# A change to a kernel

A Trainium2 kernel in raw Bass. Each change is traced through the code before it is run; then its result is given, and at the end why.

## The reference

~~~python
import numpy as np
import jax
import jax.numpy as jnp
def _softmax(x, axis=-1):
    return jax.nn.softmax(x, axis=axis)
def _gelu(x):
    return jax.nn.gelu(x, approximate=True)
def _silu(x):
    return jax.nn.silu(x)
def _sigmoid(x):
    return jax.nn.sigmoid(x)
def _layernorm(x, axis=-1, eps=1e-05):
    m = jnp.mean(x, axis=axis, keepdims=True)
    v = jnp.var(x, axis=axis, keepdims=True)
    return (x - m) / jnp.sqrt(v + eps)
def _scatter_add(tgt, idx, src, axis=0):
    return tgt.at[idx].add(src)
def _segment_sum(src, seg, n):
    return jax.ops.segment_sum(src, seg, n)
kernel_name = 'mk_gnn_preln_d2_gnn_r32_376f50'
def setup_inputs(seed: int=0):
    np.random.seed(seed)
    _w = jnp.asarray
    def _rec_inputs():
        import jax
        import jax.numpy as jnp
        _gk = jax.random.key(seed)
        x = -0.0002653 + 1 * jax.random.normal(jax.random.fold_in(_gk, 1), (50000, 128), jnp.float32)
        src = jax.random.randint(jax.random.fold_in(_gk, 2), (25000,), 0, 50000, jnp.int32)
        dst = jax.random.randint(jax.random.fold_in(_gk, 3), (25000,), 0, 50000, jnp.int32)
        _o = jnp.argsort(dst, stable=True)
        src = src[_o]
        dst = dst[_o]
        edge_attr_64 = 0.000189758 + 1.00013 * jax.random.normal(jax.random.fold_in(_gk, 12), (25000, 64), jnp.float32)
        return (x, src, dst, edge_attr_64)
    x, src, dst, edge_attr_64 = _rec_inputs()
    def _L0_gnn_setup():
        import jax, jax.numpy as jnp
        import numpy as np
        N, E, D_IN, H, D = (170000, 37500, 128, 4, 32)
        NEG_SLOPE = 0.2
        key = jax.random.key(seed)
        ks = jax.random.split(key, 8)
        x = jax.random.normal(ks[0], (N, D_IN), dtype=jnp.float32)
        W_embed = jax.random.normal(ks[1], (D_IN, H * D), dtype=jnp.float32) * (2.0 / (D_IN + H * D)) ** 0.5
        a_src = jax.random.normal(ks[2], (H, D), dtype=jnp.float32) * (2.0 / (1 + H * D)) ** 0.5
        a_dst = jax.random.normal(ks[3], (H, D), dtype=jnp.float32) * (2.0 / (1 + H * D)) ** 0.5
        W_lin = jax.random.normal(ks[4], (D_IN, H * D), dtype=jnp.float32) * (2.0 / (D_IN + H * D)) ** 0.5
        bias = jnp.zeros((H * D,), dtype=jnp.float32)
        src = jax.random.randint(ks[5], (E,), 0, N, dtype=jnp.int32)
        dst = jax.random.randint(ks[6], (E,), 0, N, dtype=jnp.int32)
        return {'x': x, 'W_embed': W_embed, 'a_src': a_src, 'a_dst': a_dst, 'W_lin': W_lin, 'bias': bias, 'src': src, 'dst': dst}
    _L0_gnn_all = _L0_gnn_setup()
    _L0_gnn_in = {k: v for k, v in _L0_gnn_all.items() if k in ('W_embed', 'a_src', 'a_dst', 'W_lin', 'bias')}
    del _L0_gnn_all
    def _L1_gnn_setup():
        import jax, jax.numpy as jnp
        import numpy as np
        N = 50000
        E = 25000
        D = 128
        BOND = 64
        key = jax.random.key(seed)
        ks = jax.random.split(key, 8)
        h = jax.random.normal(ks[0], (N, D), dtype=jnp.float32)
        edge_index = jax.random.randint(ks[1], (2, E), 0, N, dtype=jnp.int64)
        bond_emb = jax.random.normal(ks[2], (E, BOND), dtype=jnp.float32)
        lim1 = 1.0 / np.sqrt(2 * D + BOND)
        W1 = jax.random.uniform(ks[3], (2 * D + BOND, D), minval=-lim1, maxval=lim1, dtype=jnp.float32)
        b1 = jnp.zeros((D,), dtype=jnp.float32)
        lim2 = 1.0 / np.sqrt(D)
        W2 = jax.random.uniform(ks[4], (D, D), minval=-lim2, maxval=lim2, dtype=jnp.float32)
        b2 = jnp.zeros((D,), dtype=jnp.float32)
        lim3 = 1.0 / np.sqrt(BOND)
        Wa = jax.random.uniform(ks[5], (BOND, 1), minval=-lim3, maxval=lim3, dtype=jnp.float32)
        ba = jnp.zeros((1,), dtype=jnp.float32)
        return {'h': h, 'edge_index': edge_index, 'bond_emb': bond_emb, 'W1': W1, 'b1': b1, 'W2': W2, 'b2': b2, 'Wa': Wa, 'ba': ba}
    _L1_gnn_all = _L1_gnn_setup()
    _L1_gnn_in = {k: v for k, v in _L1_gnn_all.items() if k in ('W1', 'b1', 'W2', 'b2', 'Wa', 'ba')}
    del _L1_gnn_all
    return {'x': x, 'src': src, 'dst': dst, 'edge_attr_64': edge_attr_64, 'L0_gnn_W_embed': _L0_gnn_in['W_embed'], 'L0_gnn_a_src': _L0_gnn_in['a_src'], 'L0_gnn_a_dst': _L0_gnn_in['a_dst'], 'L0_gnn_W_lin': _L0_gnn_in['W_lin'], 'L0_gnn_bias': _L0_gnn_in['bias'], 'L1_gnn_W1': _L1_gnn_in['W1'], 'L1_gnn_b1': _L1_gnn_in['b1'], 'L1_gnn_W2': _L1_gnn_in['W2'], 'L1_gnn_b2': _L1_gnn_in['b2'], 'L1_gnn_Wa': _L1_gnn_in['Wa'], 'L1_gnn_ba': _L1_gnn_in['ba']}
def reference(x, src, dst, edge_attr_64, L0_gnn_W_embed, L0_gnn_a_src, L0_gnn_a_dst, L0_gnn_W_lin, L0_gnn_bias, L1_gnn_W1, L1_gnn_b1, L1_gnn_W2, L1_gnn_b2, L1_gnn_Wa, L1_gnn_ba):
    import jax
    import jax.numpy as jnp
    def _L0_gnn_ref(x, W_embed, a_src, a_dst, W_lin, bias, src, dst):
        import jax, jax.numpy as jnp
        import numpy as np
        N, E, D_IN, H, D = (170000, 37500, 128, 4, 32)
        NEG_SLOPE = 0.2
        n = x.shape[0]
        h = (x @ W_embed).reshape(n, H, D)
        dot_src = jnp.einsum('nhd,hd->nh', h, a_src)
        dot_dst = jnp.einsum('nhd,hd->nh', h, a_dst)
        z = dot_src[src] + dot_dst[dst]
        logit = jnp.where(z >= 0, z, NEG_SLOPE * z)
        m = jax.ops.segment_max(logit, dst, num_segments=n)
        e = jnp.exp(logit - m[dst])
        denom = jax.ops.segment_sum(e, dst, num_segments=n)
        prob = e / denom[dst]
        msg = h[src] * prob[:, :, None]
        out = jax.ops.segment_sum(msg, dst, num_segments=n)
        out = out.reshape(n, H * D)
        out = out + x @ W_lin
        out = out + bias[None, :]
        return out
    def _L1_gnn_ref(h, edge_index, bond_emb, W1, b1, W2, b2, Wa, ba):
        import jax, jax.numpy as jnp
        import numpy as np
        N = 50000
        E = 25000
        D = 128
        BOND = 64
        row, col = (edge_index[0], edge_index[1])
        bond_weights = jax.nn.sigmoid(bond_emb @ Wa + ba)
        messages = jnp.concatenate([h[row], h[col], bond_emb], axis=-1)
        messages = jax.nn.relu(messages @ W1 + b1) @ W2 + b2
        messages = messages * bond_weights
        h_new = jax.ops.segment_sum(messages, row, num_segments=h.shape[0])
        return h + h_new
    edge_index = jnp.stack([src, dst])
    h = jnp.maximum(_layernorm(x, axis=-1), 0.0)
    x = x + _L0_gnn_ref(h, L0_gnn_W_embed, L0_gnn_a_src, L0_gnn_a_dst, L0_gnn_W_lin, L0_gnn_bias, src, dst)
    h = jnp.maximum(_layernorm(x, axis=-1), 0.0)
    x = x + _L1_gnn_ref(h, edge_index, edge_attr_64, L1_gnn_W1, L1_gnn_b1, L1_gnn_W2, L1_gnn_b2, L1_gnn_Wa, L1_gnn_ba)
    return x
_drawn_inputs = setup_inputs
def setup_inputs(seed=0):
    import zlib
    import numpy as np
    out = dict(_drawn_inputs(seed))
    spreads = {'L0_gnn_bias': (0.0, 0.1), 'L1_gnn_b1': (0.0, 0.8), 'L1_gnn_b2': (0.0, 0.297)}
    factors = {'L0_gnn_a_src': 2.843, 'L0_gnn_a_dst': 8.0, 'L1_gnn_Wa': 4.585}
    for name, (base, spread) in spreads.items():
        noise = np.random.default_rng([zlib.crc32(name.encode()), seed]).standard_normal(out[name].shape)
        drawn = base * np.exp(spread * noise) if base else spread * noise
        out[name] = jnp.asarray(drawn.astype(out[name].dtype))
    for name, factor in factors.items():
        out[name] = (out[name] * factor).astype(out[name].dtype)
    return out
~~~

## The kernel

This version passes the check below. Parts that the changes do not touch are left out, as marked.

~~~python
from contextlib import ExitStack
import concourse.bass as bass
from concourse import mybir
F32 = mybir.dt.float32
BF16 = mybir.dt.bfloat16
I32 = mybir.dt.int32
U8 = mybir.dt.uint8
ALU = mybir.AluOpType
ACT = mybir.ActivationFunctionType
AX_X = mybir.AxisListType.X
P = 128
D = 128
# ... lines 13 to 16 left out
NODES_PER_IT = P * ROWS
# ... lines 18 to 20 left out
def gnn_program(nc, x, src, dst, bond, w_embed, a_src, a_dst, w_lin, bias0, w1, b1, w2, b2, wa, ba, out):
# ... lines 22 to 47 left out
    with ctx:
        def sb(name, shape, dt=F32):
            return ctx.enter_context(nc.sbuf_tensor(name, shape, dt))
        def sem(name):
            return ctx.enter_context(nc.semaphore(name))
        ps = [ctx.enter_context(nc.psum_tensor(f"bank{i}", [P, 512], F32)) for i in range(8)]
        G4 = COLS_PER_IT
# ... lines 55 to 58 left out
        BD = sb("BD", [P, COLS * BOND])
# ... lines 60 to 69 left out
        gsrc = gidx[:, :, 0]
        hidx = sb("hidx", [P, 1], I32)
        hashead = sb("hashead", [P, 1])
        Rw = R[:, :, :].rearrange("p t d -> p (t d)")
        key0 = sb("key0", [P, COLS])
        key1 = sb("key1", [P, COLS])
        nextf = sb("nextf", [P, 1])
        same = sb("same", [P, COLS + 1])
        edge_max = sb("edge_max", [P, 2, HEADS])
        same_all = same[:, :]
        nsame = same[:, 1:COLS + 1]
        same = same[:, 0:COLS]
        hmask = sb("hmask", [P, COLS])
        bwc = sb("bwc", [P, 2, COLS_PER_IT])
        zbc = sb("zbc", [P, 2, COLS_PER_IT])
        ZD = sb("ZD", [P, COLS, HEADS])
# ... lines 86 to 92 stand in the diff
        wes = sb("wes", [P, D + HEADS])
        wls = sb("wls", [P, D + HEADS])
        w1s = sb("w1s", [P, 3, D])
        w2s = BD[:, 12288:12288 + D]
        abr = BD[:, 11776:11776 + 2 * D].rearrange("p (k d) -> p k d", k=2)
        zeros = BD[:, 11520:11520 + 2 * D]
        wabr = BD[:, 12416:12416 + BOND]
        babr = sb("babr", [P, 1])
        b1c = sb("b1c", [P, 1])
        brow, rest = (BD[0:3, 8704 + n * 2 * D:8704 + (n + 1) * 2 * D].rearrange("p (n d) -> p n d", n=2) for n in range(2))
        high, mid = (BD[0:3, 9216 + n * D:9216 + (n + 1) * D].bitcast(BF16).rearrange("p (n d) -> p n d", n=2) for n in range(2))
        b3 = sb("b3", [3, 2, 512], BF16)
        on3 = sb("on3", [3, P], BF16)
        LN = 24
        st = sb("st", [P, 4, LN // 2, 6])
        std = sb("std", [P, 4, LN])
# ... lines 109 to 136 left out
        XA = [t.rearrange("p (g q d) -> p g q d", g=G4, q=4) for t in (Nf, Of, Rw, Xf)]
        ld_xn = [sem(f"l0_nodes{u}") for u in range(4)]
        ld_xe = [[sem(f"l0_gathered{u}{c}") for c in range(G4)] for u in range(4)]
        N0, N1, DST, SRC = range(4)
        def edge(it, g):
            return G4 * (it - AHEAD) + g
        def edge_gathers(pool, it, landed):
            for c in range(G4):
                if it >= AHEAD + 4:
                    pool.wait_ge(out_taken, G4 * (it - 4) + c + 1)
                for s in range(2):
                    pool.indirect_dma_start(XA[it % 4][:, c, SRC - s, :], None, x,
                                            bass.IndirectOffsetOnAxis(gidx[:, edge(it, c), s:s + 1], 0),
                                            bounds_check=None, oob_is_err=False).then_inc(landed[c], 16)
        def load_nodes(sp, it):
            sp.dma_start(XA[it % 4][:, :, 0:2, :].rearrange("p g q d -> p g (q d)"),
# ... lines 153 to 156 left out
        pads_set, tri_init, consts, zeroed, wchain = (sem(n) for n in (
            "pads_set", "tri_init", "consts", "zeroed", "wchain"))
# ... lines 159 to 163 left out
        def setup_sync(sp):
# ... lines 165 to 177 left out
            with sp.If(flag > 0):
                sp.dma_start(H[:, 0:E].bitcast(I32), dst.rearrange("(o e) -> o e", o=1).to_broadcast([P, E])).then_inc(ld_all, 16)
# ... lines 180 to 188 left out
        def setup_scalar(act):
# ... lines 190 to 194 left out
                              dst[FULL * COLS:FULL * COLS + 1].rearrange("(p j) -> p j", p=1)).then_inc(ld_idx, 16)
            act.dma_start(brow[:, 0, :], bias0.rearrange("(o c) -> o c", o=1).to_broadcast([3, D])).then_inc(ld_bias, 16)
            act.dma_start(brow[:, 1, :], b2.rearrange("(o c) -> o c", o=1).to_broadcast([3, D])).then_inc(ld_bias, 16)
            act.dma_start(wes[:, 0:D], w_embed).then_inc(ld_w, 16)
            act.dma_start(wls[:, 0:D], w_lin).then_inc(ld_w, 16)
            act.dma_start(abr[:, 0, :], a_src.rearrange("(o h) d -> o (h d)", o=1).to_broadcast([P, D])).then_inc(ld_w, 16)
            act.dma_start(abr[:, 1, :], a_dst.rearrange("(o h) d -> o (h d)", o=1).to_broadcast([P, D])).then_inc(ld_w, 16)
            act.dma_start(w1s[:, 0, :], w1[0:D, :]).then_inc(ld_w, 16)
            act.dma_start(w1s[:, 1, :], w1[D:2 * D, :]).then_inc(ld_w, 16)
            act.dma_start(w1s[0:BOND, 2, :], w1[2 * D:2 * D + BOND, :]).then_inc(ld_w, 16)
            act.dma_start(w2s[:, :], w2).then_inc(ld_w, 16)
            act.dma_start(wabr[:, :], wa.rearrange("c o -> o c").to_broadcast([P, BOND])).then_inc(ld_w, 16)
            act.dma_start(babr[:, :], ba.rearrange("(o c) -> o c", o=1).to_broadcast([P, 1])).then_inc(ld_w, 16)
            with nc.allow_non_contiguous_dma(reason="a bias per partition"):
                act.dma_start(b1c[:, :], b1.rearrange("(p o) -> p o", o=1)).then_inc(ld_w, 16)
# ... lines 210 to 217 stand in the diff
            nc.gpsimd.iota(spare[:, :], [[2 * P, G4]], base=2 * N + 1, channel_multiplier=2,
                           allow_small_or_imprecise_dtypes=True).then_inc(consts, 1)
            nc.gpsimd.iota(lane, [[1, COLS]], base=0, channel_multiplier=0,
                           allow_small_or_imprecise_dtypes=True).then_inc(lanes_set, 1)
            pool.wait_ge(ix_known, 1)
            edge_gathers(pool, AHEAD, [ld_xe[AHEAD % 4][c] for c in range(G4)])
            pool.wait_ge(order_known, 1)
            with pool.If(pool.value_load(unsorted[0:1, 0:1]) > 0):
                lim = pool.to_reg(P * COLS - 1)
                pool.wait_ge(ranks_ready, 1)
                pool.wait_ge(ld_unranked, 32)
                pool.wait_ge(bond_tail, 16)
                with pool.Fori(0, COLS) as j:
                    nc.gpsimd.tensor_copy(rank1[:, :], rank[:, bass.ds(j, 1)]).then_inc(rank_copied, 1)
                    nc.gpsimd.tensor_copy(pair1[:, :], pairs[:, bass.ds(j, 1), :].rearrange("p o s -> p (o s)")).then_inc(rank_copied, 1)
                    nc.gpsimd.tensor_copy(bond1[:, :], H[:, bass.ds(j * BOND, BOND)]).then_inc(rank_copied, 1)
                    pool.wait_ge(rank_copied, 3 * j + 3)
                    pool.sem_inc(rank_go, 1)
                    pool.indirect_dma_start(ranked, bass.IndirectOffsetOnAxis(rank1[:, 0:1], 0), pair1[:, :], None,
                                            bounds_check=lim, oob_is_err=True).then_inc(ranked_out, 16)
                    pool.indirect_dma_start(bonds, bass.IndirectOffsetOnAxis(rank1[:, 0:1], 0), bond1[:, :], None,
                                            bounds_check=lim, oob_is_err=True).then_inc(ranked_out, 16)
                    pool.wait_ge(ranked_out, 32 * j + 32)
                    pool.sem_inc(rank_go, 1)
                pool.wait_ge(ix_again, 1)
                for c in range(G4):
# ... lines 244 to 250 stand in the diff
            links = [0]
            def link(ins):
                links[0] += 1
                ins.then_inc(wchain, 1)
                dve.wait_ge(wchain, links[0])
            nc.vector.memset(key0i[:, :], PAD).then_inc(pads_set, 1)
            nc.vector.memset(key1i[:, :], PAD).then_inc(pads_set, 1)
            nc.vector.memset(nexti[:, :], PAD).then_inc(pads_set, 1)
            nc.vector.memset(zeros, 0.0).then_inc(zeroed, 1)
            nc.vector.memset(epsc[:, :], EPS)
            nc.vector.memset(on3[:, :], 1.0)
            nc.vector.memset(b3[:, :, :], 0.0).then_inc(pads_set, 1)
            nc.vector.memset(st[:, :, :, :], 0.0)
            nc.vector.memset(nsame[:, :], 0.0)
            link(nc.vector.memset(same[:, 0:1], 0.0))
            dve.wait_ge(ld_idx, 16 * 8)
            nc.vector.tensor_copy(key0[:, :], key0i[:, :])
            nc.vector.tensor_copy(key1[:, :], key1i[:, :])
            link(nc.vector.tensor_copy(nextf[:, :], nexti[:, :]))
            nc.vector.tensor_scalar(gidx[:, :, 0], key1[:, :], float(N - 1), None, ALU.min)
            nc.vector.tensor_scalar(gidx[:, :, 1], key0[:, :], float(N - 1), None, ALU.min).then_inc(ix_known, 1)
            nc.vector.tensor_tensor(falls[:, 0:COLS - 1], key0[:, 1:COLS], key0[:, 0:COLS - 1], ALU.is_lt)
# ... lines 273 to 279 stand in the diff
            nc.vector.tensor_scalar(brow, high, ident[0:3, 0:1], None, ALU.mult)
            link(nc.vector.tensor_tensor(rest, rest, mid, ALU.subtract))
            link(nc.vector.scalar_tensor_tensor(brow, mid, ident[0:3, 1:2], brow, ALU.mult, ALU.add))
            for layer in range(2):
                c = 3 + layer
                nc.vector.scalar_tensor_tensor(b3[:, layer, 0:c * D].rearrange("p (c d) -> p c d", d=D),
                                               rest[:, layer, :].unsqueeze(1).to_broadcast([3, c, D]), ident[0:3, 2:3],
                                               brow[:, layer, :].unsqueeze(1).to_broadcast([3, c, D]), ALU.mult, ALU.add
                                               ).then_inc(b_parts, 1)
            dve.wait_ge(summed, 1)
            nc.vector.tensor_scalar(unsorted[:, :], ps[0][:, 0:1], 1.0, None, ALU.min).then_inc(order_known, 1)
            dve.wait_ge(order_known, 1)
            with dve.If(dve.value_load(unsorted[0:1, 0:1]) > 0):
                chained = [0]
                def chain(ins):
                    chained[0] += 1
# ... lines 296 to 304 left out
                with dve.Fori(0, COLS) as j:
# ... lines 306 to 312 left out
                    for c in range(NCH):
                        keys = H[:, c * CH * COLS:(c + 1) * CH * COLS]
                        before = ltri[:, P + c * CH:P + (c + 1) * CH].rearrange("p (q o) -> p q o", o=1).to_broadcast([P, CH, COLS])
                        chain_j(nc.vector.scalar_tensor_tensor(hit, keys, k, ltri[:, 0:1].to_broadcast([P, CH * COLS]),
                                                               ALU.is_lt, ALU.mult, accum_out=count[:, c, bass.ds(j, 1)]))
                        chain_j(nc.vector.scalar_tensor_tensor(hit3, keys.rearrange("p (q j) -> p q j", j=COLS), k, before,
                                                               ALU.is_equal, ALU.mult, accum_out=count[:, NCH + c, bass.ds(j, 1)]))
                    chain_j(nc.vector.tensor_scalar(left, lane, lane[:, bass.ds(j, 1)], None, ALU.is_lt))
                    chain_j(nc.vector.scalar_tensor_tensor(hit[:, 0:COLS], key0[:, :], k, left, ALU.is_equal, ALU.mult,
                                                           accum_out=count[:, 2 * NCH, bass.ds(j, 1)]))
                chain_tail = base + per * COLS + 2
                nc.vector.tensor_reduce(left, count.rearrange("p n j -> p j n"), AX_X, ALU.add).then_inc(counted, 1)
                nc.vector.memset(H[96:P, TAIL * BOND:COLS * BOND], 0.0).then_inc(counted, 1)
                dve.wait_ge(counted, chain_tail)
                nc.vector.tensor_copy(rank, left).then_inc(ranks_ready, 1)
                dve.wait_ge(ld_ranked, 32)
                for t, res in ((nextf[:, :], nexti[:, :]), (key0[:, :], pairs[:, :, 0]), (key1[:, :], pairs[:, :, 1])):
                    last = nc.vector.tensor_copy(t, res)
                last.then_inc(counted, 1)
                dve.wait_ge(counted, chain_tail + 1)
                for c in range(G4):
                    dve.wait_ge(ld_xe[AHEAD % 4][c], 32)
# ... lines 335 to 341 stand in the diff
        sa, var = (Nf[:, n * 16:(n + 1) * 16].rearrange("p (u t) -> p u t", u=2) for n in range(2))
        sm, sc = Nf[:, 32:40], Nf[:, 40:48]
        def mean_of(slot):
            return st3[:, slot, :, 1]
        def spread_of(slot):
            return st3[:, slot, :, 2]
        def stats(tile_ap, t):
            return nc.vector.bn_stats(stc[:, t, :], tile_ap)
        def moments(link, par, lo, hi, done):
            link(nc.vector.tensor_tensor(sm[:, lo:hi], stc[:, lo:hi, 1], stc[:, lo:hi, 4], ALU.subtract))
            nc.vector.tensor_tensor(sa[:, par, lo:hi], stc[:, lo:hi, 1], stc[:, lo:hi, 4], ALU.add)
            nc.vector.tensor_tensor(sc[:, lo:hi], stc[:, lo:hi, 2], stc[:, lo:hi, 5], ALU.add)
            link(nc.vector.tensor_tensor(sm[:, lo:hi], sm[:, lo:hi], sm[:, lo:hi], ALU.mult))
            nc.vector.scalar_tensor_tensor(var[:, par, lo:hi], sm[:, lo:hi], D / 4.0, sc[:, lo:hi], ALU.mult, ALU.add).then_inc(done, 1)
        def scales(link, par, lo, hi, done):
            link(nc.vector.reciprocal(rstd[:, par, lo:hi], std[:, par, lo:hi]))
# ... lines 358 to 371 left out
        OT = [BD[:, u * 3072:(u + 1) * 3072].rearrange("p (g w) -> p g w", g=G4) for u in range(4)]
        st_o = [[sem(f"l0_stored{u}{half}") for half in range(2)] for u in range(4)]
        st_b = [sem(f"l0_spilled{u}") for u in range(4)]
        var_ready, std_ready, norm_ready, re_ready, rn_ready = (sem(n) for n in (
# ... lines 376 to 380 left out
        psT, psA, psB = ps[0:2], ps[2:4], ps[4:8]
# ... lines 382 to 384 left out
        def nodes(it):
            return 0 <= it < ITS
        def edges(it):
            return AHEAD <= it < STOP
        def ahead(it):
            return it < ITS
        def rows_turn(it):
            return ITS + (1, 2, 4)[it - ITS]
        def late_turn(it):
            return ITS + (3, 5, 6)[it - ITS]
# ... lines 395 to 401 left out
        def base_rows(u, g):
            return OT[u][:, g, 0:4 * D].rearrange("p (r s d) -> p r s d", r=2, s=2)[:, :, 1, :]
# ... lines 404 to 406 left out
        def rows_sync(sp, flag):
            def store(it, half):
                u = it % 4
                sp.wait_ge(rows_done, 2 * it + half + 1)
                rows = out[node0(it):node0(it) + NODES_PER_IT, :].rearrange("(p g r) w -> p g (r w)", g=G4, r=2)
                p0 = (NODES_PER_IT * ITS - N) // ROWS if it == ITS - 1 else 0
                for lo, hi in ((p0, 32), (32, P)) if p0 else ((0, P),):
                    sp.dma_start(rows[lo:hi, 2 * half:2 * half + 2, :], OT[u][lo:hi, 2 * half:2 * half + 2, 0:4 * D]
                                 ).then_inc(st_o[u][half], 16)
            for it in range(STOP):
                u = it % 4
                if nodes(it - 3):
                    store(it - 3, 1)
                if nodes(it - 2):
                    store(it - 2, 0)
                if edges(it) or nodes(it + 4):
                    sp.wait_ge(out_taken, G4 * (it + 1))
                if edges(it):
                    sp.dma_start(spill[:, edge(it, 0) * D:edge(it, G4) * D].rearrange("p (c d) -> p c d", c=G4),
                                 OT[u][:, :, 5 * D:6 * D]).then_inc(st_b[u], 16)
                if nodes(it + 4):
# ... lines 428 to 439 left out
        def rows_vector(dve):
            links = [0]
            def link(ins):
                links[0] += 1
                ins.then_inc(prepared, 1)
                dve.wait_ge(prepared, links[0])
            def measure(it, lo, hi):
                u, last = it % 4, None
                for pair in range(lo, hi):
                    g = pair // 2
                    if not (edges(it) if pair % 2 else nodes(it)):
                        continue
                    if pair == 0:
                        dve.wait_ge(ld_xn[u], 16 * (it // 4 + 1))
                    if pair % 2:
                        dve.wait_ge(ld_xe[u][g], 32 * edge_turns(it))
                    q = 2 * (pair % 2)
                    last = nc.vector.bn_stats(st[:, u, pair, :], XA[u][:, g, q:q + 2, :].rearrange("p q d -> p d q"))
                return last
# ... lines 459 to 468 stand in the diff
                                        ALU.mult, ALU.add).then_inc(re_ready, 1)
            def scales(u, lo, hi, turn):
                dve.wait_ge(std_ready, turn)
                nc.vector.reciprocal(rstd[:, u, lo:hi], std[:, u, lo:hi]).then_inc(vchain, 1)
                dve.wait_ge(vchain, turn)
                nc.vector.scalar_tensor_tensor(nmr[:, u, lo:hi], mean_of(u)[:, lo:hi], -1.0, rstd[:, u, lo:hi],
                                               ALU.mult, ALU.mult).then_inc(norm_ready, 1)
            def source_scales(it):
                nc.vector.tensor_copy(rsrc[:, edge(it, 0):edge(it, G4)], rstd[:, it % 4, SRC:16:4])
            def take(it, g):
                u = it % 4
                if nodes(it) and nodes(it - 4) and g % 2 == 0:
                    dve.wait_ge(st_o[u][g // 2], 16 * (it // 4))
                if edges(it - 4) and g == 0:
                    dve.wait_ge(st_b[u], 16 * edge_turns(it - 4))
                dve.wait_ge(mm_done, G4 * it + g + 1)
                lo, hi = 0 if nodes(it) else 2, 3 if edges(it) else 2
                b = psB[g]
                if edges(it):
                    nc.vector.tensor_copy(ZD[:, edge(it, g):edge(it, g) + 1, :], b[:, 3 * D:3 * D + HEADS].unsqueeze(1))
                nc.vector.tensor_tensor(OT[u][:, g, :].rearrange("p (r s d) -> p r s d", r=3, s=2)[:, lo:hi, 1, :],
                                        b[:, lo * D:hi * D].rearrange("p (r d) -> p r d", d=D), XA[u][:, g, lo:hi, :],
                                        ALU.add).then_inc(out_taken, 1)
            def add_rows(it, half):
                dve.wait_ge(h1_ready, 2 * it + half + 1)
                rows = OT[it % 4][:, 2 * half:2 * half + 2, 0:4 * D].rearrange("p g (r s d) -> p g r s d", r=2, s=2)
                nc.vector.tensor_tensor(rows[:, :, :, 1, :], rows[:, :, :, 1, :], rows[:, :, :, 0, :], ALU.add).then_inc(rows_done, 1)
            far = float(2 ** 20)
            e, off, hends = BD[:, 9760:9760 + COLS], BD[:, 9956:9956 + COLS], BD[:, 10240:10240 + COLS]
            def edge_ends():
                nc.vector.tensor_scalar(hmask[:, :], key0[:, :], key0[:, 0:1], None, ALU.is_equal)
                link(nc.vector.tensor_tensor(same[:, 1:COLS], key0[:, 1:COLS], key0[:, 0:COLS - 1], ALU.is_equal))
# ... lines 501 to 503 left out
            def scatter_rows():
                nc.vector.tensor_reduce(hashead[:, :], hends, AX_X, ALU.add)
                link(nc.vector.tensor_tensor(emask[:, :], e, hends, ALU.subtract))
# ... lines 507 to 522 left out
            rs4 = rsrc.unsqueeze(2).to_broadcast([P, COLS, HEADS])
# ... lines 524 to 556 left out
            def body(it):
                if it:
                    take(it - 1, G4 - 1)
                if edges(it):
                    scale_dst(it, 3)
                if nodes(it - 1):
                    last = measure_rows(it - 1, 3)
                    if not ahead(it + 2):
                        last.then_inc(var_ready, 1)
                if edges(it + 1) and not ahead(it + 1):
                    measure(it + 1, 4, 8).then_inc(var_ready, 1)
                if ahead(it + 1):
                    scales((it + 1) % 4, 0, LN if nodes(it - 2) else 16, it + 2)
                    if edges(it + 1):
                        source_scales(it + 1)
                elif it + 1 == ITS:
                    scales(ITS % 4, 16, LN, rows_turn(ITS))
                if ahead(it + 2):
                    measure(it + 2, 2, 5)
                logits(it, 0)
                take(it, 0)
                if it == 0:
                    edge_ends()
                if it == 1:
                    logit_weights()
                if it == 2:
# ... lines 583 to 591 stand in the diff
                if nodes(it):
                    measure_rows(it, 0)
                if nodes(it - 3):
                    add_rows(it - 3, 1)
                logits(it, 1)
                take(it, 1)
                if edges(it + 1):
                    if not ahead(it + 1):
                        if nodes(it - 1):
                            scales((it + 2) % 4, 16, LN, rows_turn(it + 2))
                        scales((it + 1) % 4, 0, 16, late_turn(it + 1))
                        source_scales(it + 1)
                        dve.wait_ge(norm_ready, late_turn(it + 1))
                        scale_dst(it + 1, 0)
                    scale_dst(it + 1, 1)
                if ahead(it + 2):
                    measure(it + 2, 5, 8).then_inc(var_ready, 1)
                if nodes(it):
# ... lines 610 to 616 left out
                if edges(it + 1):
                    scale_dst(it + 1, 2)
                if nodes(it):
                    measure_rows(it, 2)
                if ahead(it + 3):
                    measure(it + 3, 0, 2)
                if edges(it + 2) and not ahead(it + 2):
                    measure(it + 2, 0, 4)
                if nodes(it - 2):
                    add_rows(it - 2, 0)
                logits(it, 3)
            for n in range(2):
                measure(n, 0, 8).then_inc(var_ready, 1)
# ... lines 630 to 645 left out
            for n in range(2):
                hs = slice(2 * n, 2 * n + 2)
                nc.vector.tensor_tensor(Z[:, :, hs], Z[:, :, hs], run[:, :, hs], ALU.subtract).then_inc(s_shift, 1)
# ... lines 649 to 657 left out
        def rows_scalar(act):
            def take_h(it, g):
                act.wait_ge(mm_done, G4 * it + g + 1)
                nc.scalar.copy(H3[:, edge(it, g):edge(it, g) + 1, :], psA[g % 2][:, 0:HW].unsqueeze(1)).then_inc(h_taken, 1)
            def root(u, lo, hi, turn):
                act.wait_ge(var_ready, turn)
                nc.scalar.activation(std[:, u, lo:hi], spread_of(u)[:, lo:hi], ACT.Sqrt, bias=epsc[:, 0:1],
                                     scale=1.0 / D).then_inc(std_ready, 1)
            def scale_nodes(it, g):
                u = it % 4
                if g % 2 == 0 and nodes(it - 4):
                    act.wait_ge(st_o[u][g // 2], 16 * (it // 4))
                for r in range(2):
                    t = 4 * g + r
                    last = nc.scalar.activation(OT[u][:, g, 2 * r * D:(2 * r + 1) * D], XA[u][:, g, r, :], ACT.Identity,
                                                bias=nmr[:, u, t:t + 1], scale=rstd[:, u, t:t + 1])
                last.then_inc(rn_ready, 1)
            def normal_rows(it, g):
                u, slot = it % 4, (it + 3) % 4
                for r in range(2):
                    t = 16 + 2 * g + r
                    w = 2 * r * D
                    last = nc.scalar.activation(OT[u][:, g, w:w + D], OT[u][:, g, w + D:w + 2 * D], ACT.Relu,
# ... lines 681 to 683 left out
            def body(it):
                for g in range(G4):
# ... lines 686 to 688 left out
                    lo, hi = 0 if nodes(it) else 2 * D, 4 * D if edges(it) else 2 * D
                    nc.scalar.activation(TS[:, g % 2, lo:hi], psT[g % 2][:, lo:hi], ACT.Relu).then_inc(ts_ready, 1)
                    if g == 0 and edges(it - 1):
                        take_h(it - 1, G4 - 1)
                    if g and edges(it):
                        take_h(it, g - 1)
                    if g < 2 and nodes(it):
                        scale_nodes(it, g + 2)
                    if g >= 2 and nodes(it + 1):
                        scale_nodes(it + 1, g - 2)
                    if g == 0 and it + 1 < STOP:
                        act.wait_ge(norm_ready, it + 2 if ahead(it + 1) else rows_turn(it + 1))
                    if nodes(it - 2):
                        normal_rows(it - 2, g)
                    if g == 3 and ahead(it + 2):
                        root((it + 2) % 4, 0, LN if nodes(it - 1) else 16, it + 3)
                    if g == 3 and it + 2 == ITS:
                        root(ITS % 4, 16, LN, rows_turn(ITS))
                    if g == 1 and edges(it + 1) and not ahead(it + 1):
                        if nodes(it - 1):
                            root((it + 2) % 4, 16, LN, rows_turn(it + 2))
                        root((it + 1) % 4, 0, 16, late_turn(it + 1))
# ... lines 711 to 717 left out
                    act.wait_ge(dummy_rows, 16 * 4)
                    act.wait_ge(bond_tail, 16)
                body(it)
            take_h(STOP - 1, G4 - 1)
            nc.scalar.activation(std[:, 0, 0:1], epsc[:, :], ACT.Exp)
            for n in range(2):
                hs = slice(2 * n, 2 * n + 2)
                act.wait_ge(s_shift, n + 1)
                nc.scalar.activation(Z[:, :, hs], Z[:, :, hs], ACT.Exp).then_inc(s_exp, 1)
        def rows_tensor(pe):
            def flip(it, g):
                u = it % 4
                if edges(it):
                    pe.wait_ge(re_ready, edge(it, g) + 1)
                if nodes(it):
# ... lines 733 to 741 stand in the diff
                if it:
                    pe.wait_ge(out_taken, G4 * it + g - 3)
                if edges(it) and edge(it, g) >= 2:
                    pe.wait_ge(h_taken, edge(it, g) - 1)
                lo, hi = 0 if nodes(it) else 2 * D, 3 * D + HEADS if edges(it) else 2 * D
                nc.tensor.matmul(b[:, lo:hi], on3[:, :], b3[:, 0, lo:hi], start=True, stop=False, skip_group_check=True)
                pe.wait_ge(ts_ready, G4 * it + g + 1)
                if edges(it):
                    nc.tensor.matmul(a[:, 0:D + HEADS], t[:, SRC * D:(SRC + 1) * D], wes[:, :], start=True, stop=True, skip_group_check=True)
                if nodes(it):
                    for r in range(2):
                        last = nc.tensor.matmul(b[:, r * D:(r + 1) * D], t[:, r * D:(r + 1) * D], wls[:, 0:D],
                                                start=False, stop=r == 1 and not edges(it), skip_group_check=True)
                if edges(it):
                    last = nc.tensor.matmul(b[:, 2 * D:3 * D + HEADS], t[:, DST * D:(DST + 1) * D], wls[:, :],
                                            start=False, stop=True, skip_group_check=True)
# ... lines 758 to 782 left out
        (sc_x1, sc_var, sc_std, sc_norm, sc_h1, sc_rows, sc_chain, sc_carry, sc_heads, sc_tail, sc_tailrow) = (
            sem("sc_" + n) for n in ("x1", "var", "std", "norm", "h1", "rows", "chain", "carry", "heads",
# ... lines 785 to 819 left out
        def sums_vector(dve):
# ... lines 821 to 825 left out
            def body(it, u, k):
# ... lines 827 to 834 left out
                pv = Z[:, at, :].unsqueeze(3).to_broadcast([P, G4, HEADS, HD])
# ... lines 836 to 862 left out
                if before:
                    nc.vector.scalar_tensor_tensor(nmr[:, prev, 0:G4], mean_of(prev)[:, 0:G4], -1.0, rstd[:, prev, 0:G4],
                                                   ALU.mult, ALU.mult).then_inc(sc_norm, 1)
                if more:
                    mark(nc.vector.tensor_tensor(rec[:, 2 + par, :, :], rec[:, par, :, :],
                                                 rsrc[:, after].unsqueeze(2).to_broadcast([P, G4, HEADS]), ALU.mult))
# ... lines 869 to 892 left out
                    last = nc.vector.bn_stats(st[:, par, pair, :], RO4[u][:, 2 * pair:2 * pair + 2, D:W].rearrange("p c d -> p d c"))
                last.then_inc(sc_var, 1)
                if it == DOUBLED:
                    nc.vector.tensor_scalar(gsrc, gsrc, 2.0, None, ALU.mult).then_inc(sc_gathers, 1)
                if it == DOUBLED + 2:
                    first = blk(ROWED[-1]) * G4 + LANE
                    dve.wait_ge(sc_gathers, 1)
                    nc.vector.tensor_scalar(ocol[:, ::-1], gidx[:, first::G4 * SPAN, 0][:, 0:len(ROWED)], float(ROWB), None,
                                            ALU.mult).then_inc(sc_gathers, 1)
                if isinstance(it, int) and it == ITS - 4:
                    join_weights(base + STEPS)
                if isinstance(it, int) and it == ITS - 3:
                    weights()
            def join_weights(at):
                n = [at]
                def link(ins):
# ... lines 909 to 914 stand in the diff
                nc.vector.scalar_tensor_tensor(carry_mask, keyr[:, 0:P], key0[:, COLS - 1:COLS], utri[:, :], ALU.is_equal, ALU.mult
                                               ).then_inc(sc_masks, 1)
                nc.vector.tensor_scalar(m_h, keyr, key0[:, 0:1], None, ALU.is_equal)
                link(nc.vector.tensor_scalar(m_t, keyr, key0[:, COLS - 1:COLS], None, ALU.is_equal))
                nc.vector.tensor_scalar(p_h, m_h, -1.0, BIG, ALU.add, ALU.mult)
                link(nc.vector.tensor_scalar(p_t, m_t, -1.0, BIG, ALU.add, ALU.mult))
                dve.wait_ge(sc_ends, 1)
                for s, m in enumerate((p_h, p_t)):
                    for half in range(2):
                        last = nc.vector.tensor_tensor(work[:, s, :, half * P:(half + 1) * P],
                                                       ps[1 + half][:, :].rearrange("p (h q) -> p h q", q=P),
                                                       m[:, half * P:(half + 1) * P].unsqueeze(1).to_broadcast([P, HEADS, P]), ALU.add)
                link(last)
                for s in range(2):
                    last = nc.vector.tensor_reduce(tot[:, s, :], work[:, s, :, :], AX_X, ALU.max)
                link(last)
                nc.vector.tensor_tensor(drop[:, 0, :], edge_max[:, 0, :], tot[:, 0, :], ALU.subtract)
                nc.vector.tensor_tensor(drop[:, 1, :], edge_max[:, 1, :], tot[:, 1, :], ALU.subtract).then_inc(sc_drop, 1)
# ... lines 933 to 941 left out
            mark(nc.vector.tensor_tensor(rec[:, 3, :, :], rec[:, 1, :, :], rsrc[:, 0:G4].unsqueeze(2).to_broadcast([P, G4, HEADS]),
# ... lines 943 to 947 left out
            def link(ins):
                n[0] += 1
                ins.then_inc(sc_chain, 1)
                dve.wait_ge(sc_chain, n[0])
            heads3 = "p (h d) -> p h d"
            def per_head(v):
                return v.unsqueeze(2).to_broadcast([P, HEADS, HD])
# ... lines 955 to 959 left out
            nc.vector.scalar_tensor_tensor(nmr[:, 0, 0:G4], mean_of(0)[:, 0:G4], -1.0, rstd[:, 0, 0:G4],
# ... lines 961 to 984 left out
        def sums_tensor(pe):
# ... lines 986 to 988 left out
            for q in range(2):
                last = nc.tensor.transpose(ps[0][:, q * P:(q + 1) * P], key0[:, q * (COLS - 1):q * (COLS - 1) + 1].to_broadcast([P, P]),
                                           ident[:, :])
            last.then_inc(sc_keys, 1)
            for q in range(2):
                for h in range(HEADS):
                    last = nc.tensor.transpose(ps[1 + q][:, h * P:(h + 1) * P], edge_max[:, q, h:h + 1].to_broadcast([P, P]),
                                               ident[:, :])
            last.then_inc(sc_ends, 1)
            def body(it, u, k):
                pe.wait_ge(sc_diag, it + 1)
                pe.wait_ge(sc_x1, it + 1)
                for c in range(G4):
                    first = isinstance(it, int) and it == 0 and c == 0
                    final = isinstance(it, int) and it == ITS - 1 and c == G4 - 1
                    nc.tensor.matmul(ps[6][:, 0:D], DG[u][:, c, :], BS4[u][:, c, :], start=first, stop=final, skip_group_check=True)
                    last = nc.tensor.matmul(ps[5][:, 0:D], DG[u][:, c, :], H[:, col(it * G4 + c)], start=first, stop=final,
                                            skip_group_check=True)
# ... lines 1007 to 1012 left out
        def sums_scalar(act):
            def root(par, lo, hi, spread):
                nc.scalar.activation(std[:, par, lo:hi], spread, ACT.Sqrt, bias=epsc[:, 0:1], scale=1.0 / D).then_inc(sc_std, 1)
            def diagonals(it, u):
                act.sem_inc(sc_dgo, 1)
                for c in range(G4):
                    last = nc.scalar.activation(DG[u][:, c, :], ident[:, :], ACT.Copy, scale=hend[:, bass.ds(it * G4 + c, 1)])
# ... lines 1020 to 1154 left out
        def messages_vector(dve):
# ... lines 1156 to 1185 left out
            def weigh(it, u, k, base):
                dve.wait_ge(ld_c[u], 16 * (k + 1))
                nc.vector.tensor_tensor(bprod.rearrange("p (c b) -> p c b", b=BOND), BC4[u].rearrange("p (c b) -> p c b", b=BOND),
                                        wabr[:, :].unsqueeze(1).to_broadcast([P, G4, BOND]), ALU.mult).then_inc(ms_chain, 1)
# ... lines 1190 to 1196 left out
            def wide_keys(it, u):
                for c in range(G4):
                    kc = key1[:, bass.ds(blk(it) * G4 + c, 1)]
                    w = (1 + c) * P
                    nc.vector.tensor_scalar(S4[it % 2][:, c * G4 * P:(c + 1) * G4 * P], bK[u % 2][:, :], kc, None, ALU.is_equal)
                    nc.vector.scalar_tensor_tensor(junk4[:, c * w // 2:c * w // 2 + w], bK[u % 2][:, 0:w], kc, upto4[:, G4 * P - w:],
                                                   ALU.is_equal, ALU.mult, accum_out=cnt[:, c:c + 1])
            def pair_keys(it, u):
                for c in range(G4):
                    kc = key1[:, bass.ds(blk(it) * G4 + c, 1)]
                    p0 = c // 2 * 2 * P
                    nc.vector.tensor_scalar(S2[u % 2][:, c * 2 * P:(c + 1) * 2 * P], bK[u % 2][:, p0:p0 + 2 * P], kc, None, ALU.is_equal)
                    w = (1 + c % 2) * P
                    j0 = c // 2 * 3 * P + c % 2 * P
                    nc.vector.scalar_tensor_tensor(junk[:, j0:j0 + w], bK[u % 2][:, p0:p0 + w], kc, ltri[:, 2 * P - w:2 * P],
                                                   ALU.is_equal, ALU.mult, accum_out=cnt[:, c:c + 1])
            def match(it, u, early, reused, base):
                n = [0]
                def link(ins):
                    n[0] += 1
                    ins.then_inc(ms_chain, 1)
                    dve.wait_ge(ms_chain, base + n[0])
# ... lines 1219 to 1227 left out
                link(nc.vector.tensor_tensor(kdif, spare[:, :], k4, ALU.subtract))
# ... lines 1229 to 1255 left out
            nc.vector.tensor_copy(upto4[:, 0:P], ltri[:, 0:P])
            nc.vector.tensor_copy(upto4[:, P:2 * P], ltri[:, 0:P])
            nc.vector.tensor_copy(upto4[:, 2 * P:4 * P], ltri[:, :])
# ... lines 1259 to 1325 left out
        def messages_tensor(pe):
            def keys(it, u, k):
# ... lines 1328 to 1333 left out
                for c in range(G4):
                    last = nc.tensor.transpose(bK[u % 2][:, c * D:(c + 1) * D], kcol[:, c:c + 1].to_broadcast([P, P]), ident[:, :])
                last.then_inc(ms_keys, 1)
                for c in range(G4):
                    last = nc.tensor.transpose(bB[0:BOND, c * D:(c + 1) * D], BC4[u % 4][:, c * BOND:(c + 1) * BOND], ident[:, :])
                last.then_inc(ms_bond, 1)
            def flip_dst(it, u):
# ... lines 1341 to 1343 left out
                for c in range(G4):
                    last = nc.tensor.transpose(bD[:, c * D:(c + 1) * D], XD2[u % 2][:, c * D:(c + 1) * D], ident[:, :])
                last.then_inc(ms_flipd, 1)
            def flip(it, u, k):
# ... lines 1348 to 1350 left out
                for c in range(G4):
                    rows = XS4[u % 4][:, c, :]
                    if by_rows(it, c):
                        n = ROWED.index(it)
                        pe.wait_ge(ld_r[n % 2], 16 * P * (n // 2 + 1))
                        rows = XR2[n % 2]
                    last = nc.tensor.transpose(bS[:, c * D:(c + 1) * D], rows, ident[:, :])
# ... lines 1358 to 1368 left out
            def messages(it):
                if past(it):
                    pe.wait_ge(ms_scaled, it)
                nc.tensor.matmul(bM[:, :], on3[:, :], b3[:, 1, :], start=True, stop=False, skip_group_check=True)
                pe.wait_ge(ms_hidr, it + 1)
                for c in range(G4):
                    last = nc.tensor.matmul(bM[:, c * D:(c + 1) * D], HID[:, c * D:(c + 1) * D], w2s[:, :],
                                            start=False, stop=(c == G4 - 1), skip_group_check=True)
# ... lines 1377 to 1401 left out
            def sums(it, u, k):
# ... lines 1403 to 1407 left out
                for c in range(G4):
                    for b in range(G4) if wide else (c // 2 * 2, c // 2 * 2 + 1):
                        hot = S4[it % 2][:, (G4 * b + c) * P:(G4 * b + c + 1) * P] if wide else \
                            S2[u % 2][:, (2 * b + c % 2) * P:(2 * b + c % 2 + 1) * P]
                        last = nc.tensor.matmul(bU[:, c * D:(c + 1) * D], hot, MS[:, b * D:(b + 1) * D],
                                                start=(b == 0 if wide else b % 2 == 0), stop=(b == G4 - 1 if wide else b % 2 == 1),
                                                skip_group_check=True)
# ... lines 1415 to 1471 left out
~~~

## The check

Each version is built for the chip and then run in the instruction-level simulator with its race detector on. The run must end, and the outputs must be finite and agree with the reference within bounds. A version can fail by a data race, a semaphore race, a deadlock, NaN or inf, wrong values, a read of memory that it has not written, or a refusal by the build. The simulator fills memory that was never written with NaN and refuses most reads of bytes that still belong to an earlier tile.

## Change 1, to the kernel above

~~~diff
--- before.py
+++ after.py
@@ -86,7 +86,8 @@
         sx = sb("sx", [P, 4, COLS_PER_IT], I32)
         ident = sb("ident", [P, P])
         ltri = sb("ltri", [P, 2 * P])
-        utri = sb("utri", [P, P])
+        minus = sb("minus", [P, P])
+        utri = minus
         ones = BD[:, 12032:12032 + P]
         epsc = sb("epsc", [P, 1])
         spare = sb("spare", [P, G4])
@@ -210,8 +211,7 @@
         def setup_gpsimd(pool):
             nc.gpsimd.memset(ones, 1.0).then_inc(tri_init, 1)
             pool.wait_ge(tri_init, 1)
-            for t, pattern, mult, op in ((ident, [[-1, P]], 1, ALU.is_equal), (ltri[:, P:2 * P], [[-1, P]], 1, ALU.is_gt),
-                                         (utri, [[1, P]], -1, ALU.is_gt)):
+            for t, pattern, mult, op in ((ident, [[-1, P]], 1, ALU.is_equal), (ltri[:, P:2 * P], [[-1, P]], 1, ALU.is_gt)):
                 nc.gpsimd.affine_select(out=t[:, 0:P], in_=ones, compare_op=op, fill=0.0, base=0,
                                         pattern=pattern, channel_multiplier=mult).then_inc(consts, 1)
             nc.gpsimd.memset(ltri[:, 0:P], 1.0).then_inc(consts, 1)
@@ -244,7 +244,7 @@
                     pool.wait_ge(ld_xe[AHEAD % 4][c], 32)
                 edge_gathers(pool, AHEAD, [ld_again] * G4)
         def setup_tensor(pe):
-            pe.wait_ge(consts, 4)
+            pe.wait_ge(consts, 3)
             pe.wait_ge(checked, 1)
             nc.tensor.matmul(ps[0][:, 0:1], ltri[:, 0:P], down[:, :], start=True, stop=True).then_inc(summed, 1)
         def setup_vector(dve):
@@ -273,7 +273,8 @@
             link(nc.vector.tensor_tensor(falls[:, COLS - 1:COLS], nextf[:, :], key0[:, COLS - 1:COLS], ALU.is_lt))
             nc.vector.tensor_reduce(down[:, :], falls, AX_X, ALU.max).then_inc(checked, 1)
             dve.wait_ge(ld_bias, 16 * 2)
-            dve.wait_ge(consts, 4)
+            dve.wait_ge(consts, 3)
+            nc.vector.tensor_scalar(minus[:, :], ident[:, :], -1.0, None, ALU.mult)
             link(nc.vector.tensor_copy(high, brow))
             link(nc.vector.tensor_tensor(rest, brow, high, ALU.subtract))
             link(nc.vector.tensor_copy(mid, rest))
@@ -335,7 +336,7 @@
                 nc.vector.tensor_scalar(gidx[:, :, 0], key1[:, :], float(N - 1), None, ALU.min)
                 nc.vector.tensor_scalar(gidx[:, :, 1], key0[:, :], float(N - 1), None, ALU.min).then_inc(ix_again, 1)
                 dve.wait_ge(ld_again, 32 * G4)
-            dve.wait_ge(consts, 5)
+            dve.wait_ge(consts, 4)
             dve.wait_ge(lanes_set, 1)
         stc = st[:, 0, :, :]
         st3 = st[:, :, :, :].rearrange("p u t (s m) -> p u (t s) m", s=2)
@@ -459,10 +460,6 @@
             def measure_rows(it, g):
                 dve.wait_ge(out_taken, G4 * it + g + 1)
                 return nc.vector.bn_stats(st[:, (it + 3) % 4, 8 + g, :], base_rows(it % 4, g).rearrange("p r d -> p d r"))
-            def center_src(it):
-                u = it % 4
-                nc.vector.tensor_tensor(XA[u][:, :, SRC, :], XA[u][:, :, SRC, :],
-                                        mean_of(u)[:, SRC:16:4].unsqueeze(2).to_broadcast([P, G4, D]), ALU.subtract)
             def scale_dst(it, g):
                 u, t = it % 4, 4 * g + DST
                 nc.vector.tensor_scalar(OT[u][:, g, 4 * D:5 * D], XA[u][:, g, DST, :], rstd[:, u, t:t + 1], nmr[:, u, t:t + 1],
@@ -583,9 +580,6 @@
                     dve.wait_ge(dummy_rows, 16 * 4)
                     dve.wait_ge(bond_tail, 16)
                 if edges(it + 1):
-                    if not ahead(it + 1):
-                        dve.wait_ge(var_ready, late_turn(it + 1))
-                    center_src(it + 1)
                     if ahead(it + 1):
                         dve.wait_ge(norm_ready, it + 2)
                         scale_dst(it + 1, 0)
@@ -733,9 +727,14 @@
                     pe.wait_ge(rn_ready, G4 * it + g + 1)
                 if G4 * it + g >= 2:
                     pe.wait_ge(ts_ready, G4 * it + g - 1)
-                rows = (OT[u][:, g, 0:D], OT[u][:, g, 2 * D:3 * D], OT[u][:, g, 4 * D:5 * D], XA[u][:, g, SRC, :])
-                for q in range(0 if nodes(it) else 2, 4 if edges(it) else 2):
+                rows = (OT[u][:, g, 0:D], OT[u][:, g, 2 * D:3 * D], OT[u][:, g, 4 * D:5 * D])
+                for q in range(0 if nodes(it) else 2, 3 if edges(it) else 2):
                     last = nc.tensor.transpose(psT[g % 2][:, q * D:(q + 1) * D], rows[q], ident[:, :])
+                if edges(it):
+                    t, flipped = 4 * g + SRC, psT[g % 2][:, SRC * D:(SRC + 1) * D]
+                    nc.tensor.matmul(flipped, XA[u][:, g, SRC, :], ident[:, :], start=True, stop=False, skip_group_check=True)
+                    last = nc.tensor.matmul(flipped, mean_of(u)[:, t:t + 1].to_broadcast([P, D]), minus[:, :],
+                                            start=False, stop=True, skip_group_check=True)
                 last.then_inc(t_ready, 1)
             def product(it, g):
                 a, b, t = psA[g % 2], psB[g], TS[:, g % 2, :]
@@ -909,6 +908,7 @@
                     n[0] += 1
                     ins.then_inc(sc_chain, 1)
                     dve.wait_ge(sc_chain, n[0])
+                link(nc.vector.scalar_tensor_tensor(utri[:, :], minus[:, :], 1.0, ltri[:, P:2 * P], ALU.add, ALU.subtract))
                 dve.wait_ge(sc_keys, 1)
                 keyr = ps[0][:, 0:2 * P]
                 nc.vector.scalar_tensor_tensor(tail_mask, keyr[:, P:2 * P], key0[:, 0:1], ltri[:, P:2 * P], ALU.is_equal, ALU.mult)
~~~

### Trace

1. The hunks in order.
 - `utri` loses its own buffer. `minus` [P,P] takes the same size and `utri` is an alias of it.
 - The third `affine_select` goes, so one `consts` increment goes.
 - `setup_tensor` waits for `consts` 3 instead of 4.
 - `setup_vector` waits for 3 and writes `minus` from `ident`. Its later wait drops from 5 to 4.
 - `center_src` and its call go, with the late `var_ready` wait.
 - `flip` replaces the fourth transpose by two matmuls into columns 384:512 of `psT[g % 2]`.
 - `join_weights` rebuilds `utri` with one more `link` on `sc_chain`.

2. Space: [128,128] fp32 is 512 B per partition, removed and added once. There is no growth.

3. `consts` increments, in pool order: `ident` 1, `ltri[:, P:2*P]` 2, `memset(ltri[:, 0:P])` 3, `iota(spare)` 4.
 - `setup_tensor` reads `ltri[:, 0:P]`, which is increment 3, and waits for 3.
 - `setup_vector` reads `ident` (increment 1) after a wait for 3.
 - The last wait, 4, covers `spare`. The old pair 4 and 5 had the same meaning with `utri` counted.
 - A `consts` wait for 5 in a left-out line would hang. None is printed.

4. First write of `minus`: `tensor_scalar(minus[:, :], ident[:, :], -1.0, None, ALU.mult)` gives -1 on the diagonal and -0.0 elsewhere. It has no increment. Does the PE read it unordered?
 - The next instruction is `link(nc.vector.tensor_copy(high, brow))`, which increments and is waited for. The Trainium skill states that the Vector queue is strict FIFO.
 - The Vector then passes further waits before any `scale_dst` increments `re_ready`.
 - The PE's first use is in `flip` with `edges(it)`, behind `pe.wait_ge(re_ready, edge(it, g) + 1)`. The first value is 1, raised by `scale_dst(AHEAD, 0)`, long after. Ordered.
 - Neighbours on the Vector: `high` and `brow` do not overlap `minus`.

5. Algebra of the pair.
 - A matmul is `lhsT.T @ rhs`. With `lhsT = XA[u][:, g, SRC, :]` and `rhs = ident`, out[d,e] = x[e,d]. That equals the old transpose.
 - The second has lhsT[k,d] = mean[k] and rhs = -I, so out[d,e] = -mean[e]. The sum is x[e,d] - mean[e], the old centred value transposed.
 - Index: `t = 4 * g + SRC`, so 3, 7, 11, 15. `measure` on pair 2g+1 reads q 2:4 interleaved, so even elements are DST and odd are SRC. The view `(t s)` puts SRC at 2(2g+1)+1 = 4g+3. The removed code used `SRC:16:4`, the same four.
 - Other readers of a centred `XA[..., SRC, :]`? `take` adds `lo:hi` with hi at most 3, so q 0 to 2. `measure` ran before centring. No printed line loses anything.

6. PSUM bits in `psT[g % 2]`.
 - The three fp32 transposes write columns 0:384. The first matmul has `start=True`, which clears bits over the whole bank and not the data, so the transposed quarters stay readable.
 - It sets the bits of 384:512. The next PE instruction, `start=False`, adds there and nothing comes between. `stop=True` marks the last of the group.
 - In edge-only turns q runs over 2 alone, then the pair. In turns without edges q is 0 and 1, and `last` is a transpose. `t_ready` still rises once per flip, after the last write.
 - Overwrite of the ACT's earlier read: `pe.wait_ge(ts_ready, G4 * it + g - 1)` stands before all writes. For it=10, g=0 it wants 39, which is the relu of flip 38, the last user of that bank. Closed.

7. Operand legality. Both inputs are fp32 in SBUF, with 128 columns out in one bank. A step-0 stationary operand `[:, t:t+1].to_broadcast([P, D])` keeps the partition in dim 0. `edge_max[:, q, h:h + 1].to_broadcast([P, P])` is a transpose operand of the same form. Inputs must be finite, since a matmul sums over all 128 rows: indices are clamped to N-1, so each gathered row is real data, and the means come from those rows.

8. Does the PE see landed data and means without `center_src`?
 - `measure` waits `dve.wait_ge(ld_xe[u][g], 32 * edge_turns(it))` before `bn_stats`. Its last instruction raises `var_ready`. The ACT's `root` waits for it and raises `std_ready`, on which `scales` waits. Then `norm_ready` precedes `scale_dst`, which raises `re_ready`, on which the PE waits.
 - So gather, mean and PE read are chained. In late turns, `dve.wait_ge(norm_ready, late_turn(it + 1))` precedes `scale_dst(it + 1, 0)`. The removed `var_ready` wait served only the removed `center_src`, and the std path still waits for `var_ready`.

9. Overwrites of what the PE now reads.
 - `XA` slot u: the gather for turn it waits `out_taken` of G4*(it-4)+c+1. `take` follows `mm_done`, and that product is issued on the PE after flip(it-4, c). The Trainium skill states that matmuls complete in program order.
 - Means of turn 6 (slot 2) are first overwritten by turn 10: `measure(it + 3, 0, 2)` at the end of body 7, after `take(7, 1)` at least, so `mm_done` is 30 and flip(6, 3), number 27, is complete.
 - `measure(it + 2, 2, 5)` in body 8 follows `take(7, 3)`. The late `measure(it + 2, 0, 4)` also replaces turn it-2. `measure_rows` writes pairs 8 to 11, other bytes. Closed.

10. The rebuild of `utri`: `(minus + 1.0) - ltri[:, P:2*P]`.
 - `ltri[:, P:2*P]` keeps 1 where p - j > 0. So 1 - [p=j] - [p>j] = [j>p]. The removed select had j - p > 0, the same and exact in fp32.
 - Output over its own input is elementwise with matching indices.
 - Next reader: `carry_mask` on the Vector, behind the new `link` wait and `sc_keys`.
 - The last PE reads of `minus` are in `rows_tensor`. The product that followed had to be taken by the Vector before `ZD` could be used in the sums. The final `take` of the row phase stands in left-out lines.

11. The extra increment on `sc_chain`. Inside `join_weights(base + STEPS)` every wait is `n[0]` from `at`, so all shift together. Turns ITS-3 and later, and the second `link` after the loop, start from a base whose formula is left out. If it held the number of joins as a constant, those waits would be met one increment early. If it is counted from the links, nothing changes. The printed lines do not decide this.

12. Weighing. Values, PSUM bits, `consts` counts and overwrites close in the printed lines. The riskiest new access is the PE's direct read of `mean_of(u)`, closed by `pe.wait_ge(re_ready, edge(it, g) + 1)` before and by `dve.wait_ge(mm_done, ...)` in `take` afterwards. What remains open is the base of `sc_chain` after `join_weights`, which would appear as a race. No printed line shows that fault, so the forecast is a pass.

Verdict before the run: it passes the check (chance of passing: 76 in 100).

### Result

The version passed the check.

## Why change 1 passed

A near version produced NaN or inf:

~~~text
NonfiniteError: bank0 has 16384 nan elements, 25%
~~~

From that version to this one:

~~~diff
--- before.py
+++ after.py
@@ -580,4 +580,5 @@
                     dve.wait_ge(dummy_rows, 16 * 4)
                     dve.wait_ge(bond_tail, 16)
+                if edges(it + 1):
                     if ahead(it + 1):
                         dve.wait_ge(norm_ready, it + 2)
~~~

The easiest place to break was the hunk that removes the `center_src` call. In the passing version `if edges(it + 1):` still stands between `dve.wait_ge(bond_tail, 16)` and `if ahead(it + 1):`. So each ahead turn with edges runs `dve.wait_ge(norm_ready, it + 2)` and `scale_dst(it + 1, 0)`, which writes `OT[u][:, 0, 4 * D:5 * D]`.

The near version lacks that guard. By indentation the pair then falls into the preceding block, which the printed kernel opens with `if it == 2:`. In every other ahead turn, group 0 is never scaled. `scale_dst(it + 1, 1)` still raises `re_ready`, a bare count, so the PE's `pe.wait_ge(re_ready, edge(it, g) + 1)` can pass for group 0. The transpose then reads unwritten bytes, NaN in the simulator. The message fits: `psT[0]` is `bank0`, and 16384 is 128 × 128, one quarter of its 128 × 512. The message does not name the columns; the DST quarter is likely.

The rule comes from the code: a counting wait does not say which group was prepared. For the new pair, the PSUM page supplies the other rule: `start=True` clears bits, not data, and the adjacent `start=False` matmul adds. Behaviour on a chip: not run.

The trace in hindsight. The forecast was right. Step 6 with steps 4 and 8 decided it: the bank's bits, and the chain through `re_ready`. The recount agrees: four `consts` increments, mean indices 3, 7, 11, 15, a `ts_ready` wait of 39 against flip 38, and `mm_done` 30 against flip number 27.

Steps 4 and 8 took it as given that `scale_dst(it + 1, 0)` still runs each ahead turn; the nesting after the removal was never traced, and there the near version broke. Steps 3, 10 and 11 left doubts on unprinted lines: another `consts` wait, the last `take`, the base of `sc_chain`. The pass settles them for the checker only.

To carry over. When a statement is removed from the middle of a guarded block, check that the guard still covers what follows, and that each group counted by a semaphore such as `re_ready` is still written before its reader.
